# A change to a kernel

A Trainium2 kernel in raw Bass. Each change is traced through the code before it is run; then its result is given, and at the end why.

## The inputs

The reference program's inputs, by name, type and shape:

~~~text
x: float32 [128, 64, 128]
ctx_1024: float32 [128, 64, 128]
L0_attn_Wqkv: float32 [128, 3072]
L0_attn_Wo: float32 [1024, 128]
L0_attn_bo: float32 [128]
L0_xattn_Wq: float32 [128, 128]
L0_xattn_Wk: float32 [128, 128]
L0_xattn_Wv: float32 [128, 128]
L0_xattn_Wo: float32 [128, 128]
L0_ffn_gate_w: float32 [16, 128]
L0_ffn_gate_b: float32 [16]
L0_ffn_We1: float32 [16, 128, 64]
L0_ffn_be1: float32 [16, 64]
L0_ffn_We2: float32 [16, 64, 128]
L0_ffn_be2: float32 [16, 128]
L0_ffn_We3: float32 [16, 128, 64]
L0_ffn_be3: float32 [16, 64]
L0_ffn_ws1: float32 [128, 128]
L0_ffn_bs1: float32 [128]
L0_ffn_ws2: float32 [128, 128]
L0_ffn_bs2: float32 [128]
L0_ffn_ws3: float32 [128, 128]
L0_ffn_bs3: float32 [128]
~~~

## The kernel

This version passes the check below. Parts that the changes do not touch are left out, as marked.

~~~python
import numpy as np
import concourse.bass as bass
from concourse import mybir
from contextlib import ExitStack
def decoder_block(nc, x, ctx_in, Wqkv, Wo_a, bo, Wq, Wk, Wv, Wo_x, gate_w, gate_b,
                  We1, be1, We2, be2, We3, be3, ws1, bs1, ws2, bs2, ws3, bs3, out):
    fp32, bf16, fp32r = mybir.dt.float32, mybir.dt.bfloat16, mybir.dt.float32r
    ALU, ACT, AX = mybir.AluOpType, mybir.ActivationFunctionType, mybir.AxisListType.X
    B, S, D = x.shape
    P = 128
    GB = 16
    GROUPS = B // GB
    TOK = GB * S
    T = TOK // P
# ... lines 15 to 17 left out
    HI = H * POOL
    XH, XC = 16, 8
    HALF = XH // 2
    XQ = 4
    UX = T // 2
    XS = XQ * UX
    E, EG, EI = 16, 4, 64
# ... lines 25 to 30 left out
    MASKED = -1e9
    FAR, FARTHER = 1e30, 1e32
    x_v = x.rearrange("(g b) s d -> g (b s) d", b=GB).rearrange("g (t p) d -> g p t d", p=P)
    c_v = ctx_in.rearrange("(g b) s d -> g (b s) d", b=GB).rearrange("g (t p) d -> g p t d", p=P)
    o_v = out.rearrange("(g b) s d -> g (b s) d", b=GB).rearrange("g (t p) d -> g p t d", p=P)
    UNITS = CHUNKS * (EP + 1)
# ... lines 37 to 43 stand in the diff
        def add(i, *names):
            if i is not None:
                tiles.extend((name, i) for name in names)
        if e is None:
            add(g, "ctxT_0", "ctxT_1", "xnT1_0", "xnT1_1", *[f"M_{k}" for k in range(8)])
        add(g, *[f"V_{k}" for k in range(4)])
        add(g, "s1_0", "s1_1", "s2_0")
        add(e, "xnT3_1", "combS_0", "gate_1")
        add(g, "s1_2", "s1_3", "s2_1", "p1T_0", "p2T_0", "p1T_1", "p2T_1", "PX_0", "PX_1", "PX_2", "PX_3")
        add(g, *[f"UT_{k}" for k in range(4)], *[f"U_{k}" for k in range(4)], "Ya_0", "Ya_1")
# ... lines 54 to 71 stand in the diff
             "h1": ([(f"H1_{k}", e) for e in range(GROUPS) for k in range(UNITS)], 1),
             "h3": ([(f"H3_{k}", e) for e in range(GROUPS) for k in range(UNITS)], 1),
             "c": ([(name, e) for e in range(GROUPS) for name in combs_at], 1),
             "y": ([(f"Y_{c}", e) for e in range(GROUPS) for c in range(CHUNKS)], 1)}
    place = {}
    for ring, (tiles, n) in RINGS.items():
        for at, tile in enumerate(tiles):
            place[tile] = (ring, at % n, at // n, tiles[at - n] if at >= n else None)
    with ExitStack() as ctx:
        def sb(name, shape, dt=fp32):
            return ctx.enter_context(nc.sbuf_tensor(name, shape, dt))
        def sem(name):
            return ctx.enter_context(nc.semaphore(name))
        KQ = sb("KQ", [P, 8, TOK])
        Kx = KQ[:, 0:4, :].rearrange("p a n -> p (a n)").rearrange("p (a b n) -> p a b n", a=XH // 8, n=2 * S)
        Qx = KQ[:, 4, :]
# ... lines 88 to 107 left out
        bo_b = sb("bo_b", [P, D])
        ident = sb("ident", [P, P])
        maskb = sb("maskb", [P, 2, HALF, S], bf16)
        pick = sb("pick", [P, 2, S], bf16)
# ... lines 112 to 120 stand in the diff
        mhalf = sb("mhalf", [P, T])
        xin = sb("xin", [P, T, D])
        cin = sb("cin", [P, T, D])
        xr = [sb(f"xr{k}", [P, T, D]) for k in range(2)]
        xn = sb("xn", [P, T, D])
        xn3 = sb("xn3", [P, T, D])
        xnT = sb("xnT", [P, TOK + S])
# ... lines 128 to 142 left out
        PXUT = sb("PXUT", [P, 2, GB, HI])
        PX, UT = PXUT[:, 0], PXUT[:, 1]
        U = PX
        e2 = UT[:, QT * Q:GB].rearrange("p (q t) h -> p q t h", q=Q)
        p2T = M[:, 1, 0:TOK // HI, :].rearrange("p b h -> p (b h)")
        diag_q, diag_k = [X.rearrange("p b h -> p (b h)").rearrange("p (a c) -> p a c", c=2 * D) for X in (PX, UT)]
# ... lines 149 to 158 stand in the diff
        g3 = sb("g3", [P, T])
        gs = sb("gs", [P, T * EG])
        rank = sb("rank", [P, T * EG])
        kb = sb("kb", [P, T * EG])
        ga, gex, orig, sc, tv = [sb(f"gate{k}", [P, T, E]) for k in range(5)]
        beats = sb("beats", [P, T, EG, EG])
# ... lines 165 to 172 left out
        two = [ctx.enter_context(nc.psum_tensor(f"banks{k}", [P, 1024], fp32)) for k in range(4)]
        banks = [two[k // 2][:, 512 * (k % 2):512 * (k % 2) + 512] for k in range(8)]
        bank = {"att": banks[0:4], "h1": banks[4:5], "h3": banks[5:6], "c": banks[6:7], "y": banks[7:8]}
        full = {(r, k): sem(f"{r}{k}_full") for r, (_, n) in RINGS.items() for k in range(n)}
        loaded_q = [sem(f"loaded_q{s}") for s in range(3)]
        loaded_x, loaded_w, loaded_e, loaded_m = sem("loaded_x"), sem("loaded_w"), sem("loaded_e"), sem("loaded_m")
        diag_cleared, diag_ready = sem("diag_cleared"), sem("diag_ready")
        const_step, consts, plane_ready = sem("const_step"), sem("consts"), sem("plane_ready")
        setup_ps, setup_cp = sem("setup_ps"), sem("setup_cp")
        x_loaded, c_loaded, xr_ready = sem("x_loaded"), sem("c_loaded"), sem("xr_ready")
        var_ready, rstd_ready, xn_ready, xnT_ready = (
            sem("var_ready"), sem("rstd_ready"), sem("xn_ready"), sem("xnT_ready"))
        var3_ready, rstd3_ready, xn3_ready, xnT3_ready = (
            sem("var3_ready"), sem("rstd3_ready"), sem("xn3_ready"), sem("xnT3_ready"))
        w_split, hi_ready, lo_ready = sem("w_split"), sem("hi_ready"), sem("lo_ready")
        ctxT_ready, Kx_ready, V_ready = sem("ctxT_ready"), sem("Kx_ready"), sem("V_ready")
        pooled_ready, M_ready = sem("pooled_ready"), sem("M_ready")
# ... lines 190 to 198 stand in the diff
        out_ready, stored = sem("out_ready"), sem("stored")
        vec_step = sem("vec_step")
        read = {}
        for n in range(2):
            read |= {f"gate_{n}": (dg_ready, 2, n), f"combS_{n}": (combT_ready, 4, 3 * n), f"combT_{n}": (combT_ready, 4, 1 + n),
                     f"xnT1_{n}": (xnT_ready, 4, n), f"xnT2_{n}": (xnT_ready, 4, 2 + n),
                     f"xnT3_{n}": (hi_ready, 2, n), f"ctxT_{n}": (ctxT_ready, 2, n), f"KT_{n}": (Kx_ready, 2, n),
                     f"QT_{n}": (Qx_ready, 2, n), f"Y_{n}": (out_ready, 2, n), f"s2_{n}": (d2_ready, 2, n),
                     f"p1T_{n}": (p1T_ready, 2, n), f"p2T_{n}": (p2T_ready, 2, n), f"Ya_{n}": (attn_added, 2, n)}
        for n in range(4):
            read |= {f"V_{n}": (V_ready, 4, n), f"s1_{n}": (d1_ready, 4, n), f"PX_{n}": (PX_ready, 4, n),
# ... lines 210 to 218 stand in the diff
            read[f"H1_{k}"] = (sil_ready, UNITS, k)
            if k in PAIRED:
                read |= {f"H3_{k}": (hid_ready, len(PAIRED), PAIRED.index(k)), f"C_{k}": (hT_ready, UNITS, k)}
            else:
                read[f"H3_{k}"] = (hT_ready, UNITS, k)
        block = ctx.enter_context(nc.Block())
        def ps(g, name):
            return bank[place[name, g][0]][place[name, g][1]]
        issued = {ring: 0 for ring in RINGS}
        def wait_free(pe, g, name):
            ring, k, use, before = place[name, g]
            assert RINGS[ring][0][issued[ring]] == (name, g), (name, g, RINGS[ring][0][issued[ring]])
            issued[ring] += 1
            if before is not None:
                signal, per, n = read[before[0]]
                pe.wait_ge(signal, before[1] * per + n + 1)
        def wait_full(eng, g, name):
            ring, k, use, _ = place[name, g]
            eng.wait_ge(full[ring, k], use + 1)
        def fulled(g, name):
            return full[place[name, g][:2]]
# ... lines 240 to 244 left out
        def _(sp):
# ... lines 246 to 249 left out
            sp.dma_start(xin[:], x_v[0]).then_inc(x_loaded, 16)
# ... lines 251 to 266 left out
            for g in range(1, GROUPS):
                sp.wait_ge(xr_ready, g)
                sp.dma_start(xin[:], x_v[g]).then_inc(x_loaded, 16)
# ... lines 270 to 272 left out
        def _(pool):
            steps = [0]
            def step(ins):
                steps[0] += 1
                ins.then_inc(const_step, 1)
                pool.wait_ge(const_step, steps[0])
# ... lines 279 to 284 left out
            step(nc.gpsimd.memset(planes[:], X_SCALE))
            step(nc.gpsimd.affine_select(out=ident[:], in_=ident[:], compare_op=ALU.not_equal, fill=1.0, base=0,
                                         pattern=[[-1, P]], channel_multiplier=1))
            step(nc.gpsimd.tensor_copy(identb[:], ident[:]))
            nc.gpsimd.memset(xnT[:, TOK:TOK + S], 0.0).then_inc(consts, 1)
# ... lines 290 to 300 stand in the diff
                           allow_small_or_imprecise_dtypes=True)
            step(nc.gpsimd.affine_select(out=planes[:], in_=planes[:], compare_op=ALU.is_ge, fill=0.0, base=0,
                                         pattern=[[-XC, 4], [-4 * XC, 4]], channel_multiplier=1))
            step(nc.gpsimd.affine_select(out=planes[:], in_=planes[:], compare_op=ALU.is_ge, fill=0.0, base=XC - 1,
                                         pattern=[[XC, 4], [4 * XC, 4]], channel_multiplier=-1))
            for q in range(XQ):
                rr = slice(32 * q, 32 * q + 32)
                for a in range(2):
                    step(nc.gpsimd.affine_select(out=maskb[rr, a], in_=maskb[rr, a], compare_op=ALU.is_ge, fill=MASKED,
# ... lines 310 to 324 stand in the diff
            step(nc.gpsimd.memset(comb[:, :, E:E + 1], 1.0))
            nc.gpsimd.tensor_copy(spread[:].rearrange("r p a i -> r (p a) i"),
                                  onehot3[:].unsqueeze(2).to_broadcast([P, E, EI])).then_inc(consts, 1)
            def store(e, c):
# ... lines 329 to 337 left out
            def low(g, c):
                half = slice(CH * c, CH * c + CH)
                pool.wait_ge(hi_ready, 2 * g + c + 1)
                nc.gpsimd.tensor_tensor(xnT3l[:, half], xnT3[:, half], xnT3h[:, half].bitcast(fp32),
                                        ALU.subtract).then_inc(lo_ready, 1)
# ... lines 343 to 368 left out
        def _(pe):
            mm, turn_over = nc.tensor.matmul, nc.tensor.transpose
            pe.wait_ge(consts, 2)
            for n, (kind, s) in enumerate(SETUP):
# ... lines 373 to 375 left out
                if kind == "T":
                    pe.wait_ge(loaded_q[s], 16)
                    for k in range(8):
                        c0 = (8 * s + k) * P
# ... lines 380 to 398 left out
            def four(g, name, src, n):
# ... lines 400 to 402 left out
                last.then_inc(fulled(g, name), 1)
            def turn_comb(e, c):
# ... lines 405 to 408 left out
                last.then_inc(fulled(e, name), 1)
            def weight(e, k):
# ... lines 411 to 415 left out
                mm(ps(e, name)[:], spread[:, pair[k], :, :], combsT[:, CH * c:CH * c + CH], start=True,
                   stop=True).then_inc(fulled(e, name), 1)
            def up(e, k):
# ... lines 419 to 423 left out
                for ring, wh, wl in (("H1", w1h, w1l), ("H3", w3h, w3l)):
# ... lines 425 to 428 left out
                    mm(ps(e, name)[:], wh[:, 2 * p:2 * p + 2, :], xh, start=False, stop=True).then_inc(fulled(e, name), 1)
            def down_to(e, k):
# ... lines 431 to 438 left out
                if n == EP:
# ... lines 440 to 444 left out
                    last.then_inc(fulled(e, name), 1)
            def unit(e, k):
                if e is None:
                    return
                up(e, k)
                if k in PAIRED:
                    weight(e, k)
                if k == EP + 1:
                    turn_comb(e, 0)
                if k:
                    down_to(e, k - 1)
                if k == EP + 1:
                    turn_comb(e, 1)
            def scores_1(g, n):
# ... lines 459 to 466 left out
                last.then_inc(fulled(g, name), 1)
            def scores_2(g, q):
# ... lines 469 to 476 left out
                last.then_inc(fulled(g, name), 1)
            def turn_probs(g, q):
# ... lines 479 to 484 left out
                last.then_inc(fulled(g, name), 1)
# ... lines 486 to 490 left out
                last.then_inc(fulled(g, name), 1)
            def pool_tokens(g, q):
                pe.wait_ge(p1T_ready, 2 * g + q + 1)
                for t in range(4):
                    for r in range(2):
# ... lines 496 to 498 left out
                        rr = slice(64 * r, 64 * r + 64)
                        last = mm(ps(g, name)[:, P * t:P * t + P], xn[rr, 4 * q + t, :], p1T[rr, q, t, :],
                                  start=True, stop=True)
                        if t == 3:
                            last.then_inc(fulled(g, name), 1)
            def scores(g, u):
                names = [f"S_{XQ * u + q}" for q in range(XQ)]
                if u % 2 == 0:
                    pe.wait_ge(Qx_ready, 2 * g + 1 + u // 2)
                for a in range(2):
                    for r in range(2):
                        for q, name in enumerate(names):
                            if a == 0 and r == 0:
                                wait_free(pe, g, name)
                            rr = slice(32 * q, 32 * q + 32)
                            mm(ps(g, name)[64 * r:64 * r + 64, :], pick[rr, a, :],
                               maskb[rr, a].rearrange("p h s -> p (h s)"), start=(a == 0), stop=False,
                               skip_group_check=True, tile_position=(32 * q, 64 * r))
                for t in range(2):
                    for r in range(2):
                        b = 4 * u + 2 * t + r
                        for q, name in enumerate(names):
                            rr = slice(32 * q, 32 * q + 32)
                            last = mm(ps(g, name)[64 * r:64 * r + 64, 256 * t:256 * t + 256],
                                      Qx[rr, S * b:S * b + S], Kx[rr, :, b, :],
# ... lines 524 to 559 stand in the diff
                            k = 2 * t + r
# ... lines 561 to 567 stand in the diff
                wait_free(pe, g, f"OT_{u}")
                for t in range(2):
                    last = turn_over(ps(g, f"OT_{u}")[:, P * t:P * t + P], On[:, 2 * u + t, :], ident[:])
                last.then_inc(fulled(g, f"OT_{u}"), 1)
            def project(g, u):
                wait_free(pe, g, f"Yx_{u}")
                pe.wait_ge(OT_ready, UX * g + u + 1)
                for t in range(2):
                    c0 = P * (2 * u + t)
                    last = mm(ps(g, f"Yx_{u}")[:, P * t:P * t + P], OnT[:, c0:c0 + P], xwT[:, 3, :],
                              start=True, stop=True)
                last.then_inc(fulled(g, f"Yx_{u}"), 1)
            wv = xwT[:, 2, :].rearrange("p (j r c) -> p r j c", r=2, c=XC)
            def values_of(g, n):
# ... lines 582 to 587 left out
                last.then_inc(fulled(g, f"V_{n}"), 1)
            def keys_of(g, c):
                wait_free(pe, g, f"KT_{c}")
                mm(ps(g, f"KT_{c}")[:], xwT[:, 1, :], ctxT[:, 512 * c:512 * c + 512], start=True,
                   stop=True).then_inc(fulled(g, f"KT_{c}"), 1)
            def moments(g, n):
                A = A1 if n < 4 else A2
                wait_free(pe, g, f"M_{n}")
# ... lines 596 to 598 left out
                last.then_inc(fulled(g, f"M_{n}"), 1)
# ... lines 600 to 607 left out
            def front_M(g, ns):
                pe.wait_ge(pooled_ready, g + 1)
                for n in ns:
                    moments(g, n)
            def turn_3(g, c):
                pe.wait_ge(xn3_ready, 2 * g + c + 1)
                four(g, f"xnT3_{c}", xn3, c)
            def gate_scores(g, c):
                name = f"gate_{c}"
                wait_free(pe, g, name)
                pe.wait_ge(xnT3_ready, 2 * g + c + 1)
                for t in range(QT):
                    t0 = P * (QT * c + t)
                    last = mm(ps(g, name)[:, E * t:E * t + E], xnT3[:, t0:t0 + P], gwT[:], start=True, stop=True)
                last.then_inc(fulled(g, name), 1)
            def turn_weights(g, c):
# ... lines 624 to 628 left out
                last.then_inc(fulled(g, name), 1)
            def agent_values(g):
                pe.wait_ge(PX_ready, 4 * g + 4)
                for n in range(4):
# ... lines 633 to 638 left out
                    last.then_inc(fulled(g, name), 1)
            def turn_values(g):
                pe.wait_ge(UT_ready, 4 * g + 4)
                for n in range(4):
# ... lines 643 to 646 left out
                    last.then_inc(fulled(g, name), 1)
            def agent_out(g):
                pe.wait_ge(p2T_ready, 2 * g + 2)
                pe.wait_ge(U_ready, 4 * g + 4)
                for q in range(Q):
# ... lines 652 to 657 left out
                    last.then_inc(fulled(g, name), 1)
            def queries(g):
                for c in range(2):
# ... lines 661 to 663 left out
                    mm(ps(g, name)[:], xwT[:, 0, :], xnT[:, 512 * c:512 * c + 512], start=True,
                       stop=True).then_inc(fulled(g, name), 1)
            def both(e, g):
                nxt = g + 1 if g is not None and g + 1 < GROUPS else None
# ... lines 668 to 722 left out
                    pe.wait_ge(w_split, 4)
                if g is not None:
                    queries(g)
                if nxt is not None:
# ... lines 727 to 760 stand in the diff
            cp = nc.scalar.copy
            for n, w in enumerate((Wq, Wk, Wv, Wo_x)):
                act.dma_start(xw[:, n, :], w).then_inc(loaded_x, 16)
            act.dma_start(gw, gate_w).then_inc(loaded_x, 16)
            for n, (kind, s) in enumerate(SETUP):
                act.wait_ge(setup_ps, n + 1)
                src = two[n % 3][:].rearrange("p (k d) -> p k d", d=P)
                if kind == "T":
                    if s < 2:
# ... lines 770 to 772 left out
                        for r in range(2):
                            rr = slice(64 * r, 64 * r + 64)
# ... lines 775 to 778 left out
                elif kind == "W":
                    dst = (A1, A2, Wvo)[s // 2]
                    cp(dst[:, 8 * (s % 2):8 * (s % 2) + 8, :], src).then_inc(setup_cp, 1)
# ... lines 782 to 785 left out
            def moved(g, name, dst, ready, src=None):
                wait_full(act, g, name)
                cp(dst, ps(g, name)[:] if src is None else src).then_inc(ready, 1)
            def silu(e, k):
                if e is None:
                    return
                wait_full(act, e, f"H1_{k}")
                nc.scalar.activation(sil[:, k % 2, :], ps(e, f"H1_{k}")[:], ACT.Silu,
                                     bias=b1[:, pair[k]:pair[k] + 1]).then_inc(sil_ready, 1)
# ... lines 795 to 813 left out
            def V_moved(g, n):
                wait_full(act, g, f"V_{n}")
                src = ps(g, f"V_{n}")[:, 0:4 * S].rearrange("p (b j c) -> p b j c", b=4, c=XC)
                for r in range(2):
                    rr = slice(64 * r, 64 * r + 64)
                    c0 = (XC + 1) * r
                    last = cp(Vx[rr, 4 * n:4 * n + 4, :, c0:c0 + XC], src[rr])
                last.then_inc(V_ready, 1)
            def M_moved(g, n):
# ... lines 823 to 838 stand in the diff
            def xn_moved(g):
                for n in range(2):
                    moved(g, f"xnT1_{n}", xnT[:, 512 * n:512 * n + 512], xnT_ready)
            def exp_agent(g, q):
                act.wait_ge(d1_ready, 4 * g + 2 * q + 2)
                nc.scalar.activation(e1[:, q], e1[:, q], ACT.Exp, scale=AGENT_SCALE).then_inc(e1_ready, 1)
                act.wait_ge(d2_ready, 2 * g + q + 1)
                nc.scalar.activation(e2[:, q], e2[:, q], ACT.Exp, scale=AGENT_SCALE).then_inc(e2_ready, 1)
            def xn3_moved(g, c):
                half = slice(CH * c, CH * c + CH)
                moved(g, f"xnT3_{c}", xnT3[:, half], xnT3_ready)
                cp(xnT3h[:, half], ps(g, f"xnT3_{c}")[:]).then_inc(hi_ready, 1)
            def exp_gate(g, c):
                act.wait_ge(dg_ready, 2 * g + c + 1)
                ts = slice(QT * c, QT * c + QT)
                nc.scalar.activation(gex[:, ts], ga[:, ts], ACT.Exp).then_inc(gex_ready, 1)
# ... lines 855 to 857 left out
            def both(e, g):
                nxt = g + 1 if g is not None and g + 1 < GROUPS else None
# ... lines 860 to 904 left out
                if g is not None:
                    for n in range(2):
                        moved(g, f"xnT2_{n}", xnT[:, 512 * n:512 * n + 512], xnT_ready)
                silu(e, 11)
                if e is None:
                    act.wait_ge(loaded_m, 16 * 10)
                if g is not None:
                    Q_moved(g, 0)
# ... lines 913 to 937 stand in the diff
            V = nc.vector
            V.memset(PXUT[:], 0.0)
            V.memset(diag_o, 0.0).then_inc(diag_cleared, 1)
            dve.wait_ge(loaded_w, 16)
            dve.wait_ge(diag_cleared, 1)
            for r in range(2):
                rr = slice(64 * r, 64 * r + 64)
                V.tensor_copy(diag_o[rr, :, P * r:P * r + P], woa[rr]).then_inc(diag_ready, 1)
            dve.wait_ge(consts, 3)
            V.tensor_reduce(plane[:], planes[:], AX, ALU.add).then_inc(plane_ready, 1)
            links = [0]
            def link(ins, *_):
                links[0] += 1
                ins.then_inc(vec_step, 1)
                dve.wait_ge(vec_step, links[0])
# ... lines 953 to 963 left out
            def norm_a(src):
                for t in range(T):
                    last = V.bn_stats(stats["a"][:, t, :], src[:, t, :])
                link(last)
                moments_of("a", var_ready, 0, T)
            def norm_e(g, c):
                dve.wait_ge(xattn_added, UX * g + 2 * c + 2)
                for t in (QT * c + 2, QT * c + 3):
                    last = V.bn_stats(stats["e"][:, t, :], xr[g % 2][:, t, :])
                link(last)
                moments_of("e", var3_ready, QT * c, QT * c + QT)
            def apply_a(src, count, halfway=lambda: None):
                mean, rstd = norms["a"][0], norms["a"][7]
                dve.wait_ge(rstd_ready, count)
                for t in range(T):
                    if t == QT:
                        halfway()
                    last = V.tensor_scalar(xn[:, t, :], src[:, t, :], mean[:, t:t + 1], rstd[:, t:t + 1],
                                           ALU.subtract, ALU.mult)
                last.then_inc(xn_ready, 1)
            def apply_e(g, c):
                mean, rstd = norms["e"][0], norms["e"][7]
                dve.wait_ge(rstd3_ready, 2 * g + c + 1)
                for t in range(QT * c, QT * c + QT):
                    last = V.tensor_scalar(xn3[:, t, :], xr[g % 2][:, t, :], mean[:, t:t + 1], rstd[:, t:t + 1],
                                           ALU.subtract, ALU.mult)
                last.then_inc(xn3_ready, 1)
            te, tg = [P, QT, E], QT * EG
            def gate_shift(g, c):
                name = f"gate_{c}"
                ts = slice(QT * c, QT * c + QT)
                wait_full(dve, g, name)
                lg = ps(g, name)[:, 0:QT * E].rearrange("p (t e) -> p t e", e=E)
                link(V.tensor_reduce(g1[:, ts], lg, AX, ALU.max))
                V.tensor_tensor(ga[:, ts], lg, g1[:, ts].unsqueeze(2).to_broadcast(te),
                                ALU.subtract).then_inc(dg_ready, 1)
# ... lines 1000 to 1035 left out
            def gate_weights(g, c):
                ts = slice(QT * c, QT * c + QT)
                cw = comb[:, ts, 0:E]
                part = [combs[:, ts, E * k:E * k + E] for k in range(3)]
# ... lines 1040 to 1044 left out
                V.tensor_tensor(part[2], ga[:, ts], part[1], ALU.subtract).then_inc(comb_ready, 1)
            def hidden(e, k):
                if e is None:
                    return
                if k not in PAIRED:
                    wait_full(dve, e, f"H3_{k}")
                    dve.wait_ge(sil_ready, UNITS * e + k + 1)
                    p = pair[k]
                    V.scalar_tensor_tensor(hT[:, k % 2, :], ps(e, f"H3_{k}")[:], b3[:, p:p + 1],
                                           sil[:, k % 2, :], ALU.add, ALU.mult).then_inc(hT_ready, 1)
                    return
                hidden_3(e, k)
                weighted(e, k)
# ... lines 1058 to 1074 left out
            def soften(g, q):
                for n in (2 * q, 2 * q + 1):
# ... lines 1077 to 1079 left out
                    V.tensor_tensor(e1[:, q, 4 * (n % 2):4 * (n % 2) + 4], s1,
                                    m1[:, n].unsqueeze(2).to_broadcast([P, 4, S]), ALU.subtract).then_inc(d1_ready, 1)
# ... lines 1082 to 1084 left out
                V.tensor_tensor(e2[:, q].rearrange("p t (h i) -> p (t h) i", i=POOL), s2,
                                m2[:].unsqueeze(2).to_broadcast([P, QT * H, POOL]), ALU.subtract).then_inc(d2_ready, 1)
            def normalise_2(g, q):
                dve.wait_ge(e2_ready, 2 * g + q + 1)
                e2v = e2[:, q].rearrange("p t (h i) -> p (t h) i", i=POOL)
                link(V.tensor_reduce(l2[:], e2v, AX, ALU.add), g)
                link(V.reciprocal(r2[:], l2[:]), g)
                V.tensor_tensor(e2v, e2v, r2[:].unsqueeze(2).to_broadcast([P, QT * H, POOL]),
                                ALU.mult).then_inc(p2_ready, 1)
            def sums_1(g, q):
# ... lines 1095 to 1114 stand in the diff
                ov = ps(g, f"O_{u}")[:, 0:2 * XH * w].rearrange("p (h c) -> p h c", c=w)
                link(V.reciprocal(rx[:], ov[:, :, XC]))
                V.tensor_tensor(On[:, 2 * u:2 * u + 2, :].rearrange("p t (h c) -> p (t h) c", c=XC), ov[:, :, 0:XC],
                                rx[:].unsqueeze(2).to_broadcast([P, 2 * XH, XC]), ALU.mult).then_inc(On_ready, 1)
            def add_x(g, u):
                wait_full(dve, g, f"Yx_{u}")
                two_x = xr[g % 2][:, 2 * u:2 * u + 2, :]
                V.tensor_tensor(two_x, two_x,
                                ps(g, f"Yx_{u}")[:, 0:2 * P].rearrange("p (t d) -> p t d", d=D),
                                ALU.add).then_inc(xattn_added, 1)
            def stats_e(g, u):
                dve.wait_ge(xattn_added, UX * g + u + 1)
                for t in (2 * u, 2 * u + 1):
                    V.bn_stats(stats["e"][:, t, :], xr[g % 2][:, t, :])
# ... lines 1129 to 1146 left out
            def both(e, g):
                nxt = g + 1 if g is not None and g + 1 < GROUPS else None
                if e is None:
                    dve.wait_ge(x_loaded, 16)
# ... lines 1151 to 1155 left out
                    for n, (w, wh, wl) in enumerate(((w1, w1h, w1l), (w3, w3h, w3l))):
                        V.tensor_copy(wh[:], w).then_inc(w_split, 1)
                        dve.wait_ge(w_split, 2 * n + 1)
                        V.tensor_tensor(wl[:], w, wh[:].bitcast(fp32), ALU.subtract).then_inc(w_split, 1)
# ... lines 1160 to 1193 left out
                if g is not None:
                    add_agent(g)
                    norm_a(xr[g % 2])
                hidden(e, 8)
                if g is not None:
                    apply_a(xr[g % 2], 2 * g + 2, lambda: hidden(e, 9))
                else:
                    hidden(e, 9)
# ... lines 1202 to 1241 stand in the diff
        'L0_xattn_Wo', 'L0_ffn_gate_w', 'L0_ffn_gate_b', 'L0_ffn_We1', 'L0_ffn_be1', 'L0_ffn_We2', 'L0_ffn_be2',
        'L0_ffn_We3', 'L0_ffn_be3', 'L0_ffn_ws1', 'L0_ffn_bs1', 'L0_ffn_ws2', 'L0_ffn_bs2', 'L0_ffn_ws3', 'L0_ffn_bs3']
def kernel(**inputs):
    import concourse.bacc as bacc
# ... lines 1246 to 1256 left out
~~~

## The check

Each version is built for the chip and then run in the instruction-level simulator with its race detector on. The run must end, and the outputs must be finite and agree with the reference within bounds. A version can fail by a data race, a semaphore race, a deadlock, NaN or inf, wrong values, a read of memory that it has not written, or a refusal by the build. The simulator fills memory that was never written with NaN and refuses most reads of bytes that still belong to an earlier tile.

## Change 1, to the kernel above

~~~diff
--- before.py
+++ after.py
@@ -37,7 +37,6 @@
     PAIRED = [k for k in range(UNITS) if k % (EP + 1)]
     pair = [k % (EP + 1) - 1 if k % (EP + 1) else EP for k in range(UNITS)]
     PERIODS = [(None, 0)] + [(e, e + 1) for e in range(GROUPS - 1)] + [(GROUPS - 1, None)]
-    MOMENTS = [(), (0, 1, 2), (3, 4, 5), (6, 7)]
     def attention_tiles(e, g):
         n = g + 1 if g is not None and g + 1 < GROUPS else None
         tiles = []
@@ -54,18 +53,23 @@
         add(e, "combS_1")
         add(g, "KT_0", "KT_1", "xnT2_0", "xnT2_1", "QT_0", "QT_1")
         add(n, "ctxT_0", "ctxT_1")
-        add(g, *[f"S_{k}" for k in range(XS)], "mT")
-        for u in range(UX):
-            add(g, *[f"ST_{XQ * u + q}" for q in range(XQ)])
-            if u:
-                add(g, f"OT_{u - 1}")
-                add(n, *[f"M_{k}" for k in MOMENTS[u]])
-            else:
+        for step in range(UX + 2):
+            if 1 <= step <= UX:
+                add(g, *[f"PT_{XQ * (step - 1) + q}" for q in range(XQ)])
+            if step < UX:
+                add(g, *[f"S_{XQ * step + q}" for q in range(XQ)])
+            if step >= 2:
+                add(g, f"OT_{step - 2}")
+            if 1 <= step <= UX:
+                add(g, f"O_{step - 1}")
+            if step == UX:
                 add(n, "xnT1_0", "xnT1_1")
-            add(g, f"O_{u}")
-            if u:
-                add(g, f"Yx_{u - 1}")
-        add(g, "xnT3_0", "gate_0", f"OT_{UX - 1}", f"Yx_{UX - 1}")
+                add(g, "xnT3_0")
+            if step > UX:
+                add(g, "gate_0")
+                add(n, *[f"M_{k}" for k in range(8)])
+            if step >= 2:
+                add(g, f"Yx_{step - 2}")
         return tiles
     combs_at = [f"C_{k}" for k in PAIRED if k < EP + 1] + ["combT_0", "combT_1"] + [f"C_{k}" for k in PAIRED if k > EP]
     RINGS = {"att": ([t for period in PERIODS for t in attention_tiles(*period)], 4),
@@ -112,9 +116,6 @@
         identb = sb("identb", [P, P], bf16)
         onehot3 = sb("onehot3", [P, E], bf16)
         spread = sb("spread", [P, EP, 2, EI], bf16)
-        pickT = sb("pickT", [P, XH // 2, 2, S], bf16)
-        shiftT = sb("shiftT", [P, TOK], bf16)
-        mparts = sb("mparts", [P, T, S], bf16)
         planes = sb("planes", [P, 4, 4])
         plane = sb("plane", [P, 4])
         down = sb("down", [P, E])
@@ -149,10 +150,9 @@
         diag_o = M[:, 0].rearrange("p b h -> p (b h)").rearrange("p (a c) -> p a c", c=2 * D)
         ctxT = sb("ctxT", [P, TOK])
         Vx = sb("Vx", [P, GB, XH // 2, 2 * (XC + 1)])
-        mx = sb("mx", [P, T, XH])
-        md = sb("md", [P, T, XH])
+        mx = sb("mx", [P, XQ, 2 * HALF // 2])
         rx = sb("rx", [P, 2 * XH])
-        PT = PXUT[:].rearrange("p a b h -> p (a b h)").rearrange("p (k n) -> p k n", k=2 * XQ)
+        pr, PT = [X.rearrange("p b h -> p (b h)").rearrange("p (k n) -> p k n", k=XQ) for X in (PX, UT)]
         On, OnT, xnT3 = KQ[:, 5, :].rearrange("p (t d) -> p t d", d=D), KQ[:, 6, :], KQ[:, 7, :]
         g1 = sb("g1", [P, T])
         g2 = sb("g2", [P, T])
@@ -190,9 +190,8 @@
         d1_ready, d2_ready, e1_ready, e2_ready = sem("d1_ready"), sem("d2_ready"), sem("e1_ready"), sem("e2_ready")
         p2_ready, p1T_ready, p2T_ready = sem("p2_ready"), sem("p1T_ready"), sem("p2T_ready")
         PX_ready, UT_ready, U_ready, attn_added = sem("PX_ready"), sem("UT_ready"), sem("U_ready"), sem("attn_added")
-        Qx_ready, mx_ready, mp_ready, mT_ready = sem("Qx_ready"), sem("mx_ready"), sem("mp_ready"), sem("mT_ready")
-        ex_ready, On_ready, OT_ready, xattn_added = (
-            sem("ex_ready"), sem("On_ready"), sem("OT_ready"), sem("xattn_added"))
+        Qx_ready, dx_ready, pr_ready, pT_ready = sem("Qx_ready"), sem("dx_ready"), sem("pr_ready"), sem("pT_ready")
+        On_ready, OT_ready, xattn_added = sem("On_ready"), sem("OT_ready"), sem("xattn_added")
         dg_ready, gex_ready, comb_ready, combT_ready = (
             sem("dg_ready"), sem("gex_ready"), sem("comb_ready"), sem("combT_ready"))
         sil_ready, hid_ready, hT_ready = sem("sil_ready"), sem("hid_ready"), sem("hT_ready")
@@ -210,9 +209,8 @@
                      f"UT_{n}": (UT_ready, 4, n), f"U_{n}": (U_ready, 4, n)}
         for n in range(8):
             read |= {f"M_{n}": (M_ready, 8, n)}
-        read["mT"] = (mT_ready, 1, 0)
         for n in range(XS):
-            read |= {f"S_{n}": (mx_ready, XS, n), f"ST_{n}": (ex_ready, XS, n)}
+            read |= {f"S_{n}": (dx_ready, XS, n), f"PT_{n}": (pT_ready, XS, n)}
         for u in range(UX):
             read |= {f"O_{u}": (On_ready, UX, u), f"OT_{u}": (OT_ready, UX, u), f"Yx_{u}": (xattn_added, UX, u)}
         for k in range(UNITS):
@@ -290,11 +288,8 @@
             step(nc.gpsimd.memset(Vx[:], 0.0))
             for r in range(2):
                 step(nc.gpsimd.memset(Vx[64 * r:64 * r + 64, :, :, (XC + 1) * r + XC:(XC + 1) * r + XC + 1], 1.0))
-            nc.gpsimd.memset(mparts[:], 0.0)
-            nc.gpsimd.memset(shiftT[:], 0.0)
             nc.gpsimd.memset(combs[:], 0.0)
             nc.gpsimd.memset(onehot3[:], 0.0)
-            step(nc.gpsimd.memset(pickT[:], 0.0))
             nc.gpsimd.memset(combT[:], 0.0)
             step(nc.gpsimd.memset(comb[:], 0.0))
             nc.gpsimd.iota(down[:], pattern=[[-1, E]], base=E, channel_multiplier=0,
@@ -310,15 +305,6 @@
                                                  base=32 * a, pattern=[[0, HALF], [-1, S]], channel_multiplier=1))
                     step(nc.gpsimd.affine_select(out=pick[rr, a], in_=pick[rr, a], compare_op=ALU.not_equal, fill=1.0,
                                                  base=32 * a, pattern=[[-1, S]], channel_multiplier=1))
-            step(nc.gpsimd.affine_select(out=shiftT[0:S].rearrange("p (b q) -> p b q", q=S),
-                                         in_=shiftT[0:S].rearrange("p (b q) -> p b q", q=S), compare_op=ALU.is_ge,
-                                         fill=MASKED, base=0, pattern=[[0, GB], [1, S]], channel_multiplier=-1))
-            step(nc.gpsimd.affine_select(out=pickT[0:S], in_=pickT[0:S], compare_op=ALU.not_equal, fill=1.0, base=0,
-                                         pattern=[[0, XH // 2], [0, 2], [-1, S]], channel_multiplier=1))
-            for k in range(3):
-                step(nc.gpsimd.affine_select(out=pickT[S:P], in_=pickT[S:P], compare_op=ALU.not_equal, fill=1.0,
-                                             base=-XH * k, pattern=[[-2, XH // 2], [-1, 2], [0, S]],
-                                             channel_multiplier=1))
             for k in range(3):
                 step(nc.gpsimd.affine_select(out=onehot3[:], in_=onehot3[:], compare_op=ALU.not_equal, fill=1.0,
                                              base=-E * k, pattern=[[-1, E]], channel_multiplier=1))
@@ -524,36 +510,21 @@
                                       start=False, stop=True, skip_group_check=True, tile_position=(32 * q, 64 * r))
                             if t == 1 and r == 1:
                                 last.then_inc(fulled(g, name), 1)
-            def turn_shifts(g):
-                wait_free(pe, g, "mT")
-                pe.wait_ge(mp_ready, g + 1)
-                for t in range(T):
-                    last = turn_over(ps(g, "mT")[:].bitcast(bf16)[S:P, P * t:P * t + P], mparts[:, t, :], identb[:])
-                last.then_inc(fulled(g, "mT"), 1)
-            def scores_T(g, u):
-                names = [f"ST_{XQ * u + q}" for q in range(XQ)]
-                if u == 0:
-                    pe.wait_ge(mT_ready, g + 1)
-                for q, name in enumerate(names):
+            def turn_probs_x(g, u):
+                for q in range(XQ):
+                    name = f"PT_{XQ * u + q}"
                     wait_free(pe, g, name)
-                    for j in range(2):
-                        mm(ps(g, name)[:, 256 * j:256 * j + 256], pickT[:, 2 * q + j, :, :],
-                           shiftT[:, 256 * u:256 * u + 256], start=(j == 0), stop=False, skip_group_check=True)
-                for j in range(2):
-                    for k in range(4):
-                        b = 4 * u + k
-                        for q, name in enumerate(names):
-                            rr = slice(32 * q, 32 * q + 32)
-                            c0 = 256 * j + S * k
-                            last = mm(ps(g, name)[:, c0:c0 + S], Kx[rr, j, b, :],
-                                      Qx[rr, S * b:S * b + S], start=False, stop=True, skip_group_check=True,
-                                      tile_position=(32 * q, 0))
-                            if j == 1 and k == 3:
-                                last.then_inc(fulled(g, name), 1)
+                    pe.wait_ge(pr_ready, XS * g + XQ * u + q + 1)
+                    for t in range(2):
+                        for j in range(2):
+                            src = pr[:, q, 256 * t + P * j:256 * t + P * j + P]
+                            c0 = 256 * j + P * t
+                            last = turn_over(ps(g, name)[:, c0:c0 + P], src, ident[:])
+                    last.then_inc(fulled(g, name), 1)
             def values(g, u):
                 name = f"O_{u}"
                 wait_free(pe, g, name)
-                pe.wait_ge(ex_ready, XS * g + XQ * u + XQ)
+                pe.wait_ge(pT_ready, XS * g + XQ * u + XQ)
                 for t in range(2):
                     for j in range(XH // 2):
                         for r in range(2):
@@ -561,7 +532,7 @@
                             c0, w = 256 * (j % 2) + S * k, 2 * (XC + 1)
                             o0 = w * (XH // 2) * t + w * j
                             last = mm(ps(g, name)[64 * r:64 * r + 64, o0:o0 + w],
-                                      PT[:, XQ * (u % 2) + j // 2, c0:c0 + S], Vx[:, 4 * u + k, j, :],
+                                      PT[:, j // 2, c0:c0 + S], Vx[:, 4 * u + k, j, :],
                                       start=True, stop=True)
                 last.then_inc(fulled(g, name), 1)
             def turn_O(g, u):
@@ -727,34 +698,31 @@
                     front_ctx(nxt)
                 if g is not None:
                     pe.wait_ge(Kx_ready, 2 * g + 2)
-                for u in range(UX):
-                    unit(e, 12 + u)
-                    if g is not None:
-                        scores(g, u)
-                unit(e, 16)
-                if g is not None:
-                    turn_shifts(g)
                     pe.wait_ge(V_ready, 4 * g + 4)
-                    for u in range(UX):
-                        scores_T(g, u)
-                        if u:
-                            turn_O(g, u - 1)
-                        if nxt is not None and u:
-                            front_M(nxt, MOMENTS[u])
-                        elif nxt is not None:
+                for step in range(UX + 2):
+                    if g is not None and 1 <= step <= UX:
+                        turn_probs_x(g, step - 1)
+                    if g is not None and step < UX:
+                        scores(g, step)
+                    unit(e, 12 + step)
+                    if g is None:
+                        continue
+                    if step >= 2:
+                        turn_O(g, step - 2)
+                    if 1 <= step <= UX:
+                        values(g, step - 1)
+                    if step == UX:
+                        if nxt is not None:
                             front_xn(nxt)
-                        values(g, u)
-                        if u:
-                            project(g, u - 1)
-                    turn_3(g, 0)
-                unit(e, 17)
-                if g is not None:
-                    gate_scores(g, 0)
-                    turn_O(g, UX - 1)
+                        turn_3(g, 0)
+                    if step > UX:
+                        gate_scores(g, 0)
+                        if nxt is not None:
+                            front_M(nxt, range(8))
+                    if step >= 2:
+                        project(g, step - 2)
                 if e is not None:
                     down_to(e, UNITS - 1)
-                if g is not None:
-                    project(g, UX - 1)
             run(pe, both)
         @block.scalar
         def _(act):
@@ -823,16 +791,20 @@
                 h0 = POOL * 4 * (n % 4)
                 moved(g, f"M_{n}", M[:, n // 4, :, h0:h0 + 4 * POOL].rearrange("p b (h i) -> p h b i", i=POOL),
                       M_ready, ps(g, f"M_{n}")[:].rearrange("p (h b i) -> p h b i", b=GB, i=POOL))
-            def shifts_moved(g):
-                moved(g, "mT", shiftT[S:P, :], mT_ready, ps(g, "mT")[:].bitcast(bf16)[S:P, :])
+            def PT_moved(g, u):
+                if u:
+                    wait_full(act, g, f"O_{u - 1}")
+                for q in range(XQ):
+                    moved(g, f"PT_{XQ * u + q}", PT[:, q, :], pT_ready)
             def O_moved(g, u):
                 c0 = 2 * P * u
                 moved(g, f"OT_{u}", OnT[:, c0:c0 + 2 * P], OT_ready, ps(g, f"OT_{u}")[:, 0:2 * P])
             def Q_moved(g, n):
                 moved(g, f"QT_{n}", Qx[:, 512 * n:512 * n + 512], Qx_ready)
             def exp_x(g, k):
-                wait_full(act, g, f"ST_{k}")
-                nc.scalar.activation(PT[:, k % (2 * XQ), :], ps(g, f"ST_{k}")[:], ACT.Exp).then_inc(ex_ready, 1)
+                act.wait_ge(dx_ready, XS * g + k + 1)
+                p = pr[:, k % XQ, :]
+                nc.scalar.activation(p, p, ACT.Exp).then_inc(pr_ready, 1)
             def ctx_moved(g):
                 for n in range(2):
                     moved(g, f"ctxT_{n}", ctxT[:, 512 * n:512 * n + 512], ctxT_ready)
@@ -913,25 +885,31 @@
                     Q_moved(g, 1)
                 if nxt is not None:
                     ctx_moved(nxt)
-                for k in range(12, 17):
-                    silu(e, k)
-                if g is not None:
-                    shifts_moved(g)
-                    for u in range(UX):
-                        for q in range(XQ):
-                            exp_x(g, XQ * u + q)
-                        if u:
-                            O_moved(g, u - 1)
-                        if nxt is not None and u:
-                            for n in MOMENTS[u]:
+                for step in range(UX + 2):
+                    if g is not None and 1 <= step <= UX:
+                        PT_moved(g, step - 1)
+                    if g is not None and step < UX:
+                        exp_x(g, XQ * step)
+                        exp_x(g, XQ * step + 1)
+                    if g is not None and 2 <= step < UX:
+                        O_moved(g, step - 2)
+                    if g is not None and step < UX:
+                        exp_x(g, XQ * step + 2)
+                        exp_x(g, XQ * step + 3)
+                    silu(e, 12 + step)
+                    if g is None:
+                        continue
+                    if step >= UX:
+                        O_moved(g, step - 2)
+                    if step == UX:
+                        if nxt is not None:
+                            xn_moved(nxt)
+                        xn3_moved(g, 0)
+                    if step > UX:
+                        exp_gate(g, 0)
+                        if nxt is not None:
+                            for n in range(8):
                                 M_moved(nxt, n)
-                        elif nxt is not None:
-                            xn_moved(nxt)
-                    xn3_moved(g, 0)
-                silu(e, 17)
-                if g is not None:
-                    exp_gate(g, 0)
-                    O_moved(g, UX - 1)
             run(act, both)
         @block.vector
         def _(dve):
@@ -1095,20 +1073,16 @@
                 dve.wait_ge(e1_ready, 2 * g + q + 1)
                 link(V.tensor_reduce(l1[:], e1[:, q], AX, ALU.add), g)
                 link(V.reciprocal(r1[:, 8 * q:8 * q + 8], l1[:]), g)
-            def maxima(g, u):
+            def shifted(g, u):
                 for q in range(XQ):
                     k = XQ * u + q
                     wait_full(dve, g, f"S_{k}")
-                    sv = ps(g, f"S_{k}")[:].rearrange("p (t h s) -> p t h s", t=2, s=S)
-                    V.tensor_reduce(mx[:, 2 * u:2 * u + 2, 4 * q:4 * q + 4], sv, AX, ALU.max,
-                                    negate=True).then_inc(mx_ready, 1)
-            def split_shifts(g):
-                part = [mparts[:, :, XH * k:XH * k + XH] for k in range(3)]
-                dve.wait_ge(mx_ready, XS * g + XS)
-                link(V.tensor_copy(part[0], mx[:]))
-                V.tensor_tensor(md[:], mx[:], part[0], ALU.subtract)
-                link(V.tensor_tensor(part[1], mx[:], part[0], ALU.subtract))
-                V.tensor_tensor(part[2], md[:], part[1], ALU.subtract).then_inc(mp_ready, 1)
+                    sv = ps(g, f"S_{k}")[:].rearrange("p (h s) -> p h s", s=S)
+                    link(V.tensor_reduce(mx[:, q], sv, AX, ALU.max))
+                    if u:
+                        wait_full(dve, g, f"PT_{k - XQ}")
+                    V.tensor_tensor(pr[:, q, :].rearrange("p (h s) -> p h s", s=S), sv,
+                                    mx[:, q].unsqueeze(2).to_broadcast([P, HALF, S]), ALU.subtract).then_inc(dx_ready, 1)
             def normalise_O(g, u):
                 wait_full(dve, g, f"O_{u}")
                 w = XC + 1
@@ -1202,40 +1176,34 @@
                 result(e, 0)
                 hidden(e, 10)
                 hidden(e, 11)
-                if nxt is not None:
-                    dve.wait_ge(x_loaded, 16 * nxt + 16)
-                    norm_a(xin)
-                for u in range(UX):
-                    hidden(e, 12 + u)
-                    if g is not None:
-                        maxima(g, u)
-                if g is not None:
-                    split_shifts(g)
-                hidden(e, 16)
-                if nxt is not None:
-                    apply_a(xin, 2 * nxt + 1)
-                if g is not None:
-                    for u in range(UX):
-                        normalise_O(g, u)
-                        if u == 0 and nxt is not None:
+                for step in range(UX + 2):
+                    if g is not None and step < UX:
+                        shifted(g, step)
+                    if g is not None and step == UX:
+                        apply_e(g, 0)
+                    hidden(e, 12 + step)
+                    if g is None:
+                        continue
+                    if step == 2 and nxt is not None:
+                        dve.wait_ge(x_loaded, 16 * nxt + 16)
+                        norm_a(xin)
+                    if step == 3 and nxt is not None:
+                        apply_a(xin, 2 * nxt + 1)
+                    if 1 <= step <= UX:
+                        normalise_O(g, step - 1)
+                    if step > UX:
+                        if nxt is not None:
                             pool_queries(nxt)
-                        if u:
-                            add_x(g, u - 1)
-                        if u == 1:
-                            stats_e(g, 0)
-                        if u == 2:
-                            norm_e(g, 0)
-                            apply_e(g, 0)
-                        if u == 3:
-                            stats_e(g, 2)
-                hidden(e, 17)
-                if g is not None:
-                    gate_shift(g, 0)
+                        gate_shift(g, 0)
+                    if step >= 2:
+                        add_x(g, step - 2)
+                        if step % 2 == 0:
+                            stats_e(g, step - 2)
+                        else:
+                            norm_e(g, (step - 3) // 2)
                 result(e, 1)
                 if g is not None:
                     gate_groups(g, 0)
-                    add_x(g, UX - 1)
-                    norm_e(g, 1)
                     gate_best(g, 0, 0)
             run(dve, both)
 _INS = ['x', 'ctx_1024', 'L0_attn_Wqkv', 'L0_attn_Wo', 'L0_attn_bo', 'L0_xattn_Wq', 'L0_xattn_Wk', 'L0_xattn_Wv',
~~~

### Trace

**Step 1. The hunks in order.**
- MOMENTS is dropped; the `att` ring list (4 banks) is rebuilt per step. `mT` and `ST_*` go; `PT_*` comes.
- pickT, shiftT, mparts and md go. `mx` becomes [P,4,8]. `pr` views PX; `PT` now views UT only.
- Semaphores mx/mp/mT/ex go; dx/pr/pT come. `read` is remapped.
- Pool loses the memsets and selects of the dropped tiles.
- PE: `turn_shifts` and `scores_T` go; `turn_probs_x` comes; `values` indexes `PT[:, j // 2]`; new step loop.
- ACT: `PT_moved` comes, `exp_x` works in place on `pr`; new step loop.
- DVE: `maxima` and `split_shifts` become `shifted`; norm_a, apply_a, pool_queries, apply_e, norm_e and gate_shift change place.

**Step 2. Sizes.** `pick[rr, a, :]` feeds 64 output partitions, so S=64, TOK=1024, T=8, UX=4, XS=16. A bank holds 512 fp32, which is HALF*S. The old PT viewed PXUT as 8 x 512, so PX and UT hold 4 x 512 each, as `pr` and `PT` need. `2 * HALF // 2` is 8, the number of (t, head) groups in a 512-column bank. SBUF use and the semaphore count both fall.

**Step 3. Does the ring list match PE issue order?** `wait_free` asserts it. Step 0: S0-3. Step 1: PT0-3, S4-7, O0. Step 2: PT4-7, S8-11, OT0, O1, Yx0. Step 3: PT8-11, S12-15, OT1, O2, Yx1. Step 4: PT12-15, OT2, O3, xnT1_0, xnT1_1, xnT3_0, Yx2. Step 5: OT3, gate_0, M0-7, Yx3. PE calls turn_probs_x, scores, unit, turn_O, values, front_xn, turn_3, gate_scores, front_M, project in that order. Units 12 to 17 use the other rings; turn_comb runs only at k = EP+1. The lists agree.

**Step 4. Is the transposed layout the one `values` reads?** In S, the row is (r, query), and column 256t+128j+(head, key) comes from `Kx[rr, :, b, :]`. `turn_probs_x` takes 128 columns at 256t+128j and puts them at c0 = 256j+128t. The result has partitions (head, key) and column 256j+128t+64r+query. `values` reads c0 = 256*(j%2)+64*(2t+r) from slot j//2. The columns are equal, and all 512 are written before `moved` copies the bank.

**Step 5. Is the causal mask in S?** The removed shiftT carried both mask and shift. The S matmuls still add `pick` times `maskb`, with equal base 32*a: key > query gets MASKED. The initial fill of these two is left out. Exp of a shifted masked score is 0, the ones column in Vx still gives the row sum, and normalise_O divides by it.

**Step 6. Races on `pr`.** DVE writes pr[q], `dx_ready`; ACT exp in place, `pr_ready`; PE waits `XS * g + XQ * u + q + 1`, reads. On the next trip DVE has `if u: wait_full(dve, g, f"PT_{k - XQ}")` before the subtract, so PE has read pr[q] and exp has ended. At u=0, S_q full follows all earlier PE reads of PX/U, since matmuls complete in program order per the Trainium skill's TensorE page. That covers agent_out's read of U and the previous group's transposes. Closed.

**Step 7. Races on `PT`, now single-buffered.** PT_moved(u) overwrites what values(u-1) reads; `wait_full(act, g, f"O_{u - 1}")` stands before it. `values` waits pT_ready XS*g+4u+4. At u=0, PT_0 full lies behind the previous values and turn_values on PE. The e2 region of UT is next written by `soften`, after a new score tile that PE issues later.

**Step 8. DVE read-after-write.** The VectorE page warns that the drain does not protect a dependent next instruction. `link(V.tensor_reduce(mx[:, q], ...))` waits on vec_step before the subtract reads mx[:, q]. The subtract has one PSUM input and one SBUF input, which is legal. dx_ready frees S only after its second read.

**Step 9. Deadlock, steps 1 and 2?** S4 needs PT0 moved: PT_moved(0) precedes ACT's exp 4. O0 needs dx of S4, which shifted(1) gives once PT0 is full. PT7 reuses O0's bank and needs On_ready 1: normalise_O(0) follows hidden(13), which needs unit 13 (issued before values(0)) and silu(13), which follows exp 7. PT_moved(1) needs O0 full, already issued. In step 2, O_moved(0) sits between exp 9 and exp 10 and waits for OT0, which needs On_ready 1 and dx of S8. Neither depends on exp 10 or silu 14. No cycle.

**Step 10. Steps 3 and 4.** PT11 reuses Yx0's bank: add_x(0) runs in DVE's step 2, and project(0) was issued with OT_ready 1. PT15 needs add_x(1), in DVE's step 3. xnT1_0 needs PT14 moved. xnT3_0 needs OT2 moved, and ACT runs O_moved(2) before xn_moved and xn3_moved. turn_3 waits for apply_e(0), whose norm_e(0) ran in step 3. Yx2 needs On_ready 4, from normalise_O(3), which needs O3.

**Step 11. Step 5 and the last group.** M0 needs hi_ready, M1 add_x(2), M2 O_moved(3), M3 dg_ready from gate_shift. pool_queries(nxt) stands before gate_shift, so front_M can proceed. M4 needs M_moved(0), after exp_gate. Yx3 needs M4 moved. DVE's add_x(3) waits last, then result(e,1), whose down_to follows project(3). With nxt None, Yx2 follows PT15, gate_0 follows O3, and Yx3 follows xnT3_0: satisfied.

**Step 12. Moved norms.** bn_stats cover tiles 0-1 by stats_e(0), 2-3 by norm_e(0), 4-5 by stats_e(2), 6-7 by norm_e(1). Rstd requests keep the order a, e0, e1; only result(e,1) now follows norm_e(1). The Pool order is left out, but norm_e(1) only posts its request, and apply_e(1) is not in this tail, so DVE reaches result(e,1) either way. xn3_moved(0) overwrites half 0 of xnT3h while unit 17 uses chunk 1.

**Step 13. Removed Pool steps.** onehot3's memset is now followed by `step(nc.gpsimd.memset(comb...))`, a waited instruction before the selects. No mention of a removed tile remains in the printed lines.

**Step 14. Forecast.** No fault follows. The riskiest new access is the single-buffered PT overwrite, closed by the wait on O_{u-1}; next is the subtract into pr, closed by the wait on PT_{k-4}. What remains is the unseen Pool order. The version is expected to pass.

Verdict before the run: it passes the check (chance of passing: 87 in 100).

### Result

The version failed with a data race.

~~~text
RaceCondition: Single-core race (core 0)
READ(KQ) without proper synchronization with prior op WRITE(KQ) which is DVE instruction #1951, but this READ is only synchronized with DVE instructions through #1949.
Prior Instruction I-13922 : DVE TensorTensor wait:S[vec_step]>=715 out=[dt.float32@KQ_set+5888:[[8192, 128], [1, 256]]] in=[dt.float32@banks1_set:[[1024, 128], [9, 32], [1, 8]], dt.float32@rx_set:[[32, 128], [1, 32], [0, 8]]] op=AluOpType.mult  update:S[On_ready]++1
Current Instruction I-8134 :  PE Matmult wait:S[OT_ready]>=31 out=[dt.float32@banks0_set+512:[[1024, 128], [1, 128]]] in=[dt.float32@ident_set:[[128, 128], [1, 128]], dt.float32@KQ_set+5888:[[8192, 128], [1, 128]]] start_tensor_calc=True stop_tensor_calc=True is_transpose=True tile_size=(128, 128) tile_position=(0, 0) 
Prior Instruction Traceback:
  File 
~~~

## Trying a fix

PE's transpose in `turn_O` reads `On` at KQ+5888 before it is ordered after DVE's multiply in `normalise_O`, #1951; it is ordered only up to #1949. 5888 = 5*1024 + 6*128, so u=3. Its wait, `OT_ready` >= 31, is 4*7+3: group 7, where `nxt` is None. `turn_O` has no `On_ready` wait and relies on the ring. Elsewhere PT_7, PT_10, PT_14 or, with `nxt`, Yx_2 reuses O's bank before OT is issued. In the last group the rebuilt list runs PT_15, OT_2, O_3, xnT3_0, Yx_2, OT_3, gate_0: OT_3 inherits OT_2's bank, while gate_0 inherits O_3's one tile later. A repair must order the read after `On_ready` 4g+u+1. A wait in `turn_O` covers every group, whatever the ring order; the other new PE readers already wait on their sources.

~~~diff
--- before.py
+++ after.py
@@ -538,4 +538,5 @@
             def turn_O(g, u):
                 wait_free(pe, g, f"OT_{u}")
+                pe.wait_ge(On_ready, UX * g + u + 1)
                 for t in range(2):
                     last = turn_over(ps(g, f"OT_{u}")[:, P * t:P * t + P], On[:, 2 * u + t, :], ident[:])
~~~

The wait counts the increment attached to the very multiply that the transpose reads. No deadlock should follow: `normalise_O(3)` needs O_3, issued in PE's step 4, and `hidden(16)` before it needs unit 16, also issued before `turn_O(3)`. In the other cases a ring wait already demanded the same count. No tile, bank or semaphore is added. The remaining risk is a second fault hidden by this one, perhaps in the moved norms or the left-out Pool order. Chance of passing: 88 in 100.

The patched version passed the check.

The run confirms that the added wait ends the reported race and that no deadlock or other fault follows under the check; the patched version was not run on a chip. The patch cures the fault and keeps the change whole. It gives up no valid overlap, since the transpose needs that product. Issuing gate_0 before OT_3, in the list and on PE, would also have put OT_3 behind O_3, but only by ring order.

## Why change 1 failed

The deciding rule comes from the code and the message: where no drain or barrier stands between the write and the read, a reader on another engine needs a chain of waits from an increment on the write, or on a later compute instruction of the writing engine. A slot wait gives one only when the increment that it counts is that one or is ordered after it; the slot wait of any tile that PE issues before the read can serve. A chip could be harmed (not run): the Trainium skill's big-picture page says engines synchronize only through semaphores, so PE may transpose stale `On`. In the old list OT3 stood four after O3; that protected it.

The trace in hindsight. Step 11 left the gap. For the last group it listed "Yx2 follows PT15, gate_0 follows O3, and Yx3 follows xnT3_0: satisfied", testing only whether each wait is met. Those waits are met, but it left OT3 out and never asked whether those waits still order `On`. No step checked the write in `normalise_O` against the read in `turn_O`; steps 6 and 7 covered `pr` and `PT` only.

Step 9's "OT0, which needs On_ready 1" holds because PT7, which PE issues before OT0, reuses O0's bank. `turn_O` itself had no such wait, and the trace did not ask which tile does this for OT3. The printed body of `turn_O` and the `read` entry of OT3's predecessor showed the gap. Step 14's "No fault follows" was therefore false, and it named the wrong riskiest access. Step 12's "only result(e,1) now follows norm_e(1)" is also false, without bearing on this race: `gate_groups(g, 0)` stood before `norm_e(g, 1)` and now follows it too. The patched version states the dependency in `turn_O` itself.

To carry over. When a change reorders a ring whose slot waits also carry data dependencies, recompute each reader's predecessor for the boundary groups as well, and check that some wait before the read counts the producer's increment or one ordered after it.
